# A change to a kernel

A Trainium2 kernel in raw Bass. Each change is traced through the code before it is run; then its result is given, and at the end why.

## The inputs

From the reference program:

~~~python
kernel_name = 'mk_adaln_ffn_d2_seqx_r8_3f1e5d'
~~~

The reference program's inputs, by name, type and shape:

~~~text
x: float32 [64, 32, 512]
itok_B_78_3631: int32 [64]
itok_B_2_6: int32 [64]
L0_cond_log_dt: float32 [32]
L0_cond_C: float32 [32, 64, 2]
L0_cond_log_A_real: float32 [32, 64]
L0_cond_A_imag: float32 [32, 64]
L0_cond_D: float32 [32]
L0_ffn_w1: float32 [1792, 512]
L0_ffn_w1_scale: float32 [14, 4]
L0_ffn_w3: float32 [1792, 512]
L0_ffn_w3_scale: float32 [14, 4]
L0_ffn_w2: float32 [512, 1792]
L0_ffn_w2_scale: float32 [4, 14]
L1_cond_W_gate: float32 [1376, 512]
L1_cond_W_up: float32 [1376, 512]
L1_cond_W_down: float32 [512, 1376]
L1_cond_A_gate: float32 [1, 16, 16, 512]
L1_cond_B_gate: float32 [1, 16, 1376, 16]
L1_cond_A_up: float32 [1, 16, 16, 512]
L1_cond_B_up: float32 [1, 16, 1376, 16]
L1_cond_A_down: float32 [1, 16, 16, 1376]
L1_cond_B_down: float32 [1, 16, 512, 16]
L1_ffn_W: float32 [512, 512]
L1_ffn_b: float32 [512]
~~~

## The kernel

This version passes the check below. Parts that the changes do not touch are left out, as marked.

~~~python
from contextlib import ExitStack
import numpy as np
import concourse.bass as bass
from concourse import mybir
F32 = mybir.dt.float32
F32R = mybir.dt.float32r
BF16 = mybir.dt.bfloat16
I32 = mybir.dt.int32
ALU = mybir.AluOpType
ACT = mybir.ActivationFunctionType
AX = mybir.AxisListType
P = 128
BATCH, HEADS, L = 64, 32, 512
TOK = BATCH * HEADS
KB = L // P
NT = 4
TT = TOK // NT
HPT = HEADS // NT
# ... lines 19 to 27 left out
GT = GB * HEADS
NSTATE = 64
NA, NB = 16, 32
KROW = L + P
YD, GD = 3, 4
ON_VECTOR = (3, 7, 11, 13, 15)
MAGIC = float(3 << 22)
LN2_HI, LN2_LO = 0.693359375, -2.12194440e-4
# ... lines 36 to 41 stand in the diff
    shape[dim] = n
    return ap.to_broadcast(shape)
def build(nc, x_t, par, d_row, length, idx, w0, sc0, w1, tab_a, tab_l, tab_bd, wq, bias, rowbase, out):
    with ExitStack() as top:
        scope = [top]
        def sb(name, shape, dt=F32):
            return scope[0].enter_context(nc.sbuf_tensor(name, shape, dt))
        def sem(name):
            return top.enter_context(nc.semaphore(name))
        krev = [nc.dram_tensor(n, (HEADS, KROW), F32, kind="Internal").ap() for n in ("krev_hi", "krev_lo")]
        ps_gu = [top.enter_context(nc.psum_tensor(f"ps_gu{i}", [P, 512], F32))[:] for i in range(3)]
        ps_d = top.enter_context(nc.psum_tensor("ps_d", [P, 4, 512], F32))
        ps_t = top.enter_context(nc.psum_tensor("ps_t", [P, 512], F32))
# ... lines 55 to 67 left out
        a_hi = sb("a_hi", [P, KB, TOK], F32R)
        a_lo = sb("a_lo", [P, KB, TOK], F32R)
        gu_hi = sb("gu_hi", [P, 2, 2, KB, P], F32R)
# ... lines 71 to 75 left out
        dn_hi = sb("dn_hi", [P, 2, L], F32R)
        dn_lo = sb("dn_lo", [P, 2, L], F32R)
        raw = sb("raw", [P, 2, 3, L])
        with ExitStack() as state_space:
            scope[0] = state_space
            par_sb = sb("par_sb", [P, 4, HEADS])
            e3 = sb("e3", [P, 3, HEADS])
            sm = [sb(f"sm{i}", [P, HEADS]) for i in range(8)]
            nri = sb("nri", [P, 2, HEADS])
# ... lines 85 to 91 stand in the diff
        scope[0] = top
        s_act = sb("s_act", [P, 2, TT])
        h_hi = sb("h_hi", [P, 2, TT], F32R)
        h_lo = sb("h_lo", [P, 2, TT], F32R)
# ... lines 96 to 107 left out
        s_chain = sem("s_chain")
# ... lines 109 to 111 left out
            if not (isinstance(n, int) and n == 0):
                eng.wait_ge(s, n)
        def mm3(pe, out_ap, st_hi, st_lo, mv_hi, mv_lo, start, stop, skip=False):
            pe.matmul(out_ap, st_hi, mv_hi, start=start, stop=False, skip_group_check=skip)
# ... lines 116 to 121 stand in the diff
        s_sc0, s_xh, s_xl = sem("s_sc0"), sem("s_xh"), sem("s_xl")
        s_grid, s_sin, s_theta, s_trig, s_sf, s_kp, s_kh, s_kl, s_kz = (sem(n) for n in (
            "s_grid", "s_sin", "s_theta", "s_trig", "s_sf", "s_kp", "s_kh", "s_kl", "s_kz"))
        s_kw = [sem(f"s_kw{t}") for t in range(NT)]
        s_step, s_pw, s_mag, s_plink, s_den = (sem(n) for n in ("s_step", "s_pw", "s_mag", "s_plink", "s_den"))
        s_raw0, s_wsc, s_whg, s_wlg, s_whd, s_wld = ([sem(f"{n}{f}") for f in range(2)] for n in (
            "s_raw0_", "s_wsc", "s_whg", "s_wlg", "s_whd", "s_wld"))
        s_conv, s_cmul, s_yhi, s_ylo = sem("s_conv"), sem("s_cmul"), sem("s_yhi"), sem("s_ylo")
        s_g, s_u, s_silu, s_mul, s_hh, s_hl, s_d = ([sem(f"{n}{f}") for f in range(2)] for n in (
            "s_g", "s_u", "s_silu", "s_mul", "s_hh", "s_hl", "s_d"))
        s_ev, s_evk, s_x1h, s_x1l = sem("s_ev"), sem("s_evk"), sem("s_x1h"), sem("s_x1l")
        s_wall, s_wsum, v_zero = sem("s_wall"), sem("s_wsum"), sem("v_zero")
        c_a, c_tr, c_ah, c_al, c_tp, c_tm, c_th, c_tl = ([sem(f"{n}{i}") for i in range(2)] for n in (
            "c_a", "c_tr", "c_ah", "c_al", "c_tp", "c_tm", "c_th", "c_tl"))
        r_l, r_lt, r_turn = sem("r_l"), sem("r_lt"), sem("r_turn")
        r_bh, r_bl, r_bl0, r_adh, r_adl = sem("r_bh"), sem("r_bl"), sem("r_bl0"), sem("r_adh"), sem("r_adl")
        r_tdm, r_tdh, r_tdl = sem("r_tdm"), sem("r_tdh"), sem("r_tdl")
        r_bd, r_bdh, r_bdl, q_bd = sem("r_bd"), sem("r_bdh"), sem("r_bdl"), sem("q_bd")
        q_td, q_tev = sem("q_td"), sem("q_tev")
        e_b, e_cc, e_qm, e_wp, e_wm, e_wq, e_ss, e_am, e_rt, e_cl, e_qb, e_tp, e_qt = (sem(n) for n in (
            "e_b", "e_cc", "e_qm", "e_wp", "e_wm", "e_wq", "e_ss", "e_am", "e_rt", "e_cl", "e_qb", "e_tp", "e_qt"))
        e_w = [sem(f"e_w{i}") for i in range(2)]
        e_zf, e_xs, e_xt, e_y, e_yb, e_gb, e_op, e_od, e_out = (sem(n) for n in (
            "e_zf", "e_xs", "e_xt", "e_y", "e_yb", "e_gb", "e_op", "e_od", "e_out"))
        ss, am, ra, cc, dq = (sb(n, [P, NSUB]) for n in ("ss", "am", "ra", "cc", "dq"))
        with ExitStack() as layer0:
            scope[0] = layer0
            scale0 = sb("scale0", [P, NF0, 12])
            cmask = sb("cmask", [P, KB, BATCH])
            toep_hi = sb("toep_hi", [P, HPT, L], F32R)
            toep_lo = sb("toep_lo", [P, HPT, L], F32R)
            with ExitStack() as lengths:
                scope[0] = lengths
                len_i = sb("len_i", [P, BATCH], I32)
                len_f = sb("len_f", [P, BATCH])
                pos = sb("pos", [P, KB, BATCH])
# ... lines 158 to 163 stand in the diff
            pow2 = sb("pow2", [P, 9])
            lgrid = sb("lgrid", [P, 64])
            shift = sb("shift", [P, 64])
            dm = sb("dm", [1, 2, HPT, NB])
            onehot = sb("onehot", [1, NA])
            zero = sb("zero", [HEADS, P])
            k_hi = sb("k_hi", [NA, 2, HPT, NB], F32R)
            k_lo = sb("k_lo", [NA, 2, HPT, NB], F32R)
            with ExitStack() as tables:
                scope[0] = tables
                theta = sb("theta", [P, HPT, 64])
                trig = sb("trig", [P, 2, HPT, 64])
# ... lines 176 to 184 left out
        pk = ps_d[0:NA, :, 0:HPT * NB].rearrange("a t (h b) -> a t h b", b=NB)
        a_hi4, a_lo4, acc4 = by_head(a_hi), by_head(a_lo), by_head(acc)
        x1b4 = x1b[:].rearrange("p k (b h) -> p k h b", h=HEADS)
        conv_bank = (ps_t[:], ps_gu[2])
# ... lines 189 to 240 left out
            return lr_raw[:, :, f * 2 * P:(f + 1) * 2 * P]
        def gather(pool, dst, table, group):
            return pool.indirect_dma_start(out=dst, out_offset=None, in_=table,
                                           in_offset=bass.IndirectOffsetOnAxis(ap=group, axis=0))
# ... lines 245 to 253 stand in the diff
                sp.dma_start(scale0[:].rearrange("p f c -> p (f c)"),
                             bass.AP(tensor=sc0.tensor, offset=0, ap=[[0, P], [1, NF0 * 12]])).then_inc(s_sc0, 16)
                for f in range(2):
                    sp.dma_start(raw[:, f].rearrange("p a n -> p (a n)"), w0[f]).then_inc(s_raw0[f], 16)
                sp.wait_ge(s_grid, 1)
                for i in range(2):
                    sp.dma_start(krev[i][:, L:KROW], zero[:]).then_inc(s_kz, 16)
# ... lines 261 to 280 stand in the diff
                for t in range(2, NT):
                    sp.dma_start(x_tile(acc, t), x_tile(x_t, t)).then_inc(s_x[t], 16)
                def weights(c):
                    for f in range(2):
                        sp.wait_ge(s_wlg[f], c)
                        sp.wait_ge(s_wld[f], c)
                        sp.dma_start(raw[:, f].rearrange("p a n -> p (a n)"),
                                     w0[bass.ds(c * 2 + f, 1)].rearrange("a p n -> p (a n)")).then_inc(s_raw0[f], 16)
                weights(1)
                sp.dma_start(rowb[:], rowbase).then_inc(s_rb, 16)
                with nc.allow_non_contiguous_dma(reason="512 small integers"):
                    for b in range(GB):
                        sp.dma_start(ixr[b * RANK:(b + 1) * RANK, :],
                                     bass.AP(tensor=idx.tensor, offset=b, ap=[[0, RANK], [GB, NG]])).then_inc(s_ix, 16)
# ... lines 295 to 297 left out
                sp.wait_ge(s_sf, 3 * NT)
# ... lines 299 to 301 left out
                for f in range(2):
                    sp.wait_ge(s_wlg[f], NC0)
                    sp.wait_ge(s_wld[f], NC0)
                    sp.dma_start(raw[:, f].rearrange("p a n -> p (a n)"), w1[f]).then_inc(s_raw0[f], 16)
                with sp.Fori(NC0, CL) as c:
                    for f in range(2):
                        sp.wait_ge(s_wlg[f], c + 1)
                        sp.wait_ge(s_wld[f], c + 1)
                        sp.dma_start(raw[:, f].rearrange("p a n -> p (a n)"),
                                     w1[bass.ds(c * 2 + (2 + f - 2 * NC0), 1)].rearrange("a p n -> p (a n)")).then_inc(s_raw0[f], 16)
# ... lines 312 to 319 left out
                sp.dma_start(bias_sb, bass.AP(tensor=bias.tensor, offset=0, ap=[[0, P], [1, L]])).then_inc(e_b, 16)
# ... lines 321 to 325 left out
            def _(pool):
# ... lines 327 to 330 left out
                pool.memset(shift[:], 0.0).then_inc(s_plink, 1)
                for k in range(9):
                    pool.memset(pow2[:, k:k + 1], float(1 << k))
                pool.memset(zero[:], 0.0).then_inc(s_grid, 1)
                pool.memset(dm[:], 0.0)
                pool.memset(onehot[:], 0.0).then_inc(s_grid, 1)
                pool_chain[0] += 1
                pool.wait_ge(s_plink, pool_chain[0])
                pool.memset(shift[:, 0:NA], 0.25)
                pool.memset(shift[0:64, 2 * NA:64], 0.25).then_inc(s_plink, 1)
                pool_chain[0] += 1
                pool.iota(pos[:], [[P, KB], [0, BATCH]], base=P - 1, channel_multiplier=-1,
                          allow_small_or_imprecise_dtypes=True).then_inc(s_grid, 1)
                def link(ins):
# ... lines 345 to 368 stand in the diff
                    if t >= 2:
                        pool.wait_ge(s_sf, 3 * (t - 1))
                    pool.memset(mg[:, :, NA - 1:NA], 1.0)
                    link(pool.memset(mg[:, :, NA + NB - 1:NA + NB], 1.0))
                    for e, first, doublings in ((NA + NB, 0, 5), (NA, 5, 4)):
                        for k in range(doublings):
                            n = 1 << k
# ... lines 376 to 392 stand in the diff
                lm = lmask[:].rearrange("p (b h) -> p b h", h=HEADS)
                pool.affine_select(out=lm, in_=lm, compare_op=ALU.is_ge, fill=0.0, base=0,
                                   pattern=[[-RANK, GB], [0, HEADS]], channel_multiplier=1).then_inc(s_grid, 1)
                pool.wait_ge(s_grid, 5)
                pool.affine_select(out=lm, in_=lm, compare_op=ALU.is_ge, fill=0.0, base=RANK - 1,
                                   pattern=[[RANK, GB], [0, HEADS]], channel_multiplier=-1).then_inc(s_grid, 1)
# ... lines 399 to 406 left out
                pool.tensor_scalar(ixr[:], ixr[:], float(RANK), 0.0, ALU.mult, ALU.add).then_inc(r_row, 1)
                pool.wait_ge(r_row, 1)
                pool.tensor_tensor(rows0[:], ixr[:], rowb[:], ALU.add).then_inc(r_row, 1)
                pool.tensor_tensor(rows[:], ixr[:], rowb[:], ALU.add).then_inc(r_row, 1)
# ... lines 411 to 448 left out
                def x_sums(first, end):
                    for s in range(first, end):
# ... lines 451 to 455 left out
                        pool.tensor_tensor(x_sum[s % 3].rearrange("p (k n) -> p k n", k=KB), a_hi[:, :, sl].bitcast(F32),
                                           a_lo[:, :, sl].bitcast(F32), ALU.add).then_inc(e_xs, 1)
# ... lines 458 to 468 left out
                for s in range(NSUB):
# ... lines 470 to 473 left out
                    pool.tensor_tensor(z[:, s], z[:, s], gb[:, s % GD], ALU.add).then_inc(e_op, 1)
            @block.tensor
            def _(pe):
                def state_sums(t):
                    pe.wait_ge(s_sf, 3 * (t + 1))
                    pe.matmul(pk[:, t], onehot[:], dm[:, t % 2], start=True, stop=True)
                    for h in range(HPT):
# ... lines 481 to 491 stand in the diff
                        if q == 1 and t:
                            pe.wait_ge(s_silu[1], t)
                        for i in range(2):
                            hh = 2 * q + i
                            for d in range(KB):
                                lags = slice(L - P * (d + 1), L - P * d)
                                h = t * HPT + hh
                                last = mm3(pe, bank[:, i, d:KB, :], toep_hi[:, hh, lags], toep_lo[:, hh, lags],
                                           a_hi4[:, 0:KB - d, h, :], a_lo4[:, 0:KB - d, h, :],
                                           start=(d == 0), stop=True, skip=True)
                        last.then_inc(s_conv, 1)
                def chunk(c, first, last_chunk):
                    for t in range(NT):
                        m = c * NT + t
                        if first:
                            pe.wait_ge(s_ylo, 4 * (t + 1))
                        for f in range(2):
# ... lines 509 to 518 left out
                                pe.wait_ge(s_silu[0], m + 1)
                            elif not (first and t == 0):
                                pe.wait_ge(s_mul[0], m)
                            for k in range(KB):
                                mv = (a_hi[:, k, t * TT:(t + 1) * TT], a_lo[:, k, t * TT:(t + 1) * TT])
# ... lines 524 to 536 stand in the diff
                            if t == 0:
                                pe.wait_ge(s_wld[f], c + 1)
                            pe.wait_ge(s_hl[f], m + 1)
                            if f == 0 and not (first and t == 0):
                                pe.wait_ge(s_ev, m)
                            for k in range(KB):
                                last = mm3(pe, ps_d[:, k], dn_hi[:, f, k * P:(k + 1) * P], dn_lo[:, f, k * P:(k + 1) * P],
                                           h_hi[:, f], h_lo[:, f], start=(f == 0), stop=(f == 1), skip=True)
                            last.then_inc(s_d[f], 1)
                def first_group(u):
# ... lines 547 to 551 left out
                        pe.wait_ge(s_silu[1], M1)
                    for j in range(2 * KB):
                        last = pe.transpose(first_bank[u][j // KB][:, (j % KB) * P:(j % KB + 1) * P],
                                            ar_raw[:, u, j * P:(j + 1) * P], ident_f[:])
# ... lines 556 to 562 stand in the diff
                    chunk(c, False, False)
                chunk(NC0 - 1, False, True)
                def transposes(u, n):
                    pe.wait_ge(c_a[u], n * 16 + 16)
# ... lines 567 to 570 left out
                def pair(i, last_pair):
                    for u in range(2):
                        first = isinstance(i, int) and i == 0
# ... lines 574 to 735 left out
                x_rows(3)
                products(3, 7)
                quantised(3)
                products(7, NSUB)
# ... lines 740 to 747 stand in the diff
                        act.wait_ge(s_sf, 3 * (t - 1))
                    act.activation(trig[:, t % 2], theta[:], ACT.Sin, scale=TWO_PI).then_inc(s_trig, 1)
                def x_high(t):
                    act.wait_ge(s_x[t], 16)
# ... lines 752 to 781 stand in the diff
                        for f in range(2):
                            act.wait_ge(s_g[f], m + 1)
                            if not (first and t == 0):
                                act.wait_ge(s_hl[f], m)
                            act.activation(s_act[:, f], ps_gu[G_BANK[f]], ACT.Silu).then_inc(s_silu[f], 1)
                            act.wait_ge(s_mul[f], m + 1)
                            if not (first and t == 0):
                                act.wait_ge(s_d[f], m)
                            act.activation(h_hi[:, f], s_act[:, f], ACT.Copy).then_inc(s_hh[f], 1)
                            if t == NT - 1:
                                if last_chunk:
                                    act.wait_ge(s_raw0[f], 16 * (NC0 + 1))
                                else:
                                    act.wait_ge(s_wsc[f], c + 2)
                                act.wait_ge(s_u[f], m + 1)
                                act.activation(gu_hi[:, f].rearrange("p a k n -> p (a k n)"),
                                               raw[:, f, 0:2].rearrange("p a n -> p (a n)"), ACT.Copy).then_inc(s_whg[f], 1)
                        if first and t == 0:
                            kernel_high(2)
                            kernel_high(3)
                        if first and t + 1 < NT:
                            conv_high(t + 1)
                        if first and t + 2 < NT:
                            x_high(t + 2)
                        if last_chunk and t == NT - 1:
                            for u in range(2):
                                act.wait_ge(c_tr[u], 1)
                                for w in range(2):
                                    ins = act.activation(ar_hi[:, u, w * KB:(w + 1) * KB].rearrange("p k n -> p (k n)"),
                                                         first_bank[u][w], ACT.Copy)
                                ins.then_inc(c_ah[u], 1)
                        if t == NT - 1:
                            for f in range(2):
                                act.wait_ge(s_d[f], m + 1)
                                act.activation(dn_hi[:, f], raw[:, f, 2], ACT.Copy).then_inc(s_whd[f], 1)
# ... lines 817 to 820 left out
                def x1_high(g):
                    act.activation(x_group(a_hi, g), x_group(x1b, g), ACT.Copy).then_inc(s_x1h, 1)
# ... lines 823 to 826 left out
                def split(u, n):
                    act.wait_ge(c_tr[u], n + 1)
                    past(act, c_tp[u], n)
                    act.activation(ar_hi[:, u].rearrange("p k n -> p (k n)"), a_bank[u], ACT.Copy).then_inc(c_ah[u], 1)
                def pair(i, last_pair):
                    for u in range(2):
                        first = isinstance(i, int) and i == 0
# ... lines 834 to 836 left out
                        act.activation(t_hi[:, :, bass.ds(i * (2 * GT) + u * GT, GT)],
                                       tm[:, u].rearrange("p (a n) -> p a n", a=2), ACT.Copy).then_inc(c_th[u], 1)
                        if not last_pair:
                            at = bass.ds(i * (2 * GT) + (2 + u) * GT, GT)
                            act.activation(a_hi[:, :, at], x1b[:, :, at], ACT.Copy).then_inc(s_x1h, 1)
# ... lines 842 to 978 left out
            def _(dve):
                def link(ins):
                    chain[0] += 1
                    ins.then_inc(s_chain, 1)
                    dve.wait_ge(s_chain, chain[0])
                def ts(o, i, a, b, op0, op1=None):
                    link(dve.tensor_scalar(o, i, a, b, op0, op1) if op1 is not None
                         else dve.tensor_scalar(o, i, a, None, op0))
                def tt(o, i, j, op):
                    link(dve.tensor_tensor(o, i, j, op))
                def stt(o, i, s, j, op0, op1):
                    link(dve.scalar_tensor_tensor(out=o, in0=i, scalar=s, in1=j, op0=op0, op1=op1))
                def exp32(o, i, n):
                    xc, k, r, p = (t[:, 0:n] for t in tmp)
                    ki = kint[:, 0:n]
                    ts(xc, i, -87.0, 88.0, ALU.max, ALU.min)
                    ts(k, xc, LOG2E, MAGIC, ALU.mult, ALU.add)
                    ts(k, k, MAGIC, None, ALU.subtract)
                    stt(r, k, -LN2_HI, xc, ALU.mult, ALU.add)
                    stt(r, k, -LN2_LO, r, ALU.mult, ALU.add)
                    ts(p, r, 1.0 / 5040, None, ALU.mult)
                    for c in (1.0 / 720, 1.0 / 120, 1.0 / 24, 1.0 / 6, 0.5, 1.0):
# ... lines 1001 to 1017 stand in the diff
                scale_1 = kint[:, 0:HEADS].bitcast(F32)
                tt(t0, tmp[3][:, 0:HEADS], scale_1, ALU.mult)
                stt(em, scale_1, -1.0, t0, ALU.add, ALU.add)
                dve.wait_ge(s_den, 1)
                link(dve.reciprocal(den, den))
                dve.wait_ge(s_sin, 2)
                sn, sh = trig_small[0], trig_small[1]
# ... lines 1025 to 1038 left out
                def state_tables(t):
                    hs = slice(t * HPT, (t + 1) * HPT)
                    tg, mg, st, fm = trig[:, t % 2], mag[:, t % 2], S[:, t % 2], Fm[:, t % 2]
                    dve.wait_ge(s_trig, t + 1)
                    if t >= 2:
                        dve.wait_ge(s_kp, t - 1)
                    tt(st, bc(c1[:, hs], 2, NA), tg[:, :, 0:NA], ALU.mult)
                    tt(S2[:], bc(c2[:, hs], 2, NA), tg[:, :, NA:2 * NA], ALU.mult)
                    tt(st, st, S2[:], ALU.add)
                    dve.wait_ge(s_mag, t + 1)
                    dve.tensor_tensor(st, st, mg[:, :, 0:NA], ALU.mult).then_inc(s_sf, 1)
# ... lines 1050 to 1058 stand in the diff
                    dve.tensor_tensor(x_tile(a_lo, t), x_tile(acc, t), x_tile(a_hi, t).bitcast(F32), ALU.subtract).then_inc(s_xl, 1)
# ... lines 1060 to 1084 stand in the diff
                    j = 4 * t + q
                    h0 = t * HPT + 2 * q
                    dve.wait_ge(s_yhi, j + 1)
# ... lines 1088 to 1105 stand in the diff
                    dve.tensor_tensor(x_group(a_lo, g), x_group(x1b, g), x_group(a_hi, g).bitcast(F32),
                                      ALU.subtract).then_inc(s_x1l, 1)
                def chunk(c, first, last_chunk):
                    for t in range(NT):
                        m = c * NT + t
                        for f in range(2):
                            dve.wait_ge(s_u[f], m + 1)
                            dve.wait_ge(s_silu[f], m + 1)
                            dve.tensor_tensor(s_act[:, f], s_act[:, f], ps_gu[U_BANK[f]], ALU.mult).then_inc(s_mul[f], 1)
                            dve.wait_ge(s_hh[f], m + 1)
                            if not (first and t == 0):
                                dve.wait_ge(s_d[f], m)
                            dve.tensor_tensor(h_lo[:, f], s_act[:, f], h_hi[:, f].bitcast(F32), ALU.subtract).then_inc(s_hl[f], 1)
                            if t == NT - 1:
                                dve.wait_ge(s_whg[f], c + 2)
                                dve.tensor_tensor(gu_lo[:, f].rearrange("p a k n -> p (a k n)"),
                                                  raw[:, f, 0:2].rearrange("p a n -> p (a n)"),
                                                  gu_hi[:, f].rearrange("p a k n -> p (a k n)").bitcast(F32),
                                                  ALU.subtract).then_inc(s_wlg[f], 1)
                        if first and t == 0:
                            kernel_low(2)
                            kernel_low(3)
                        if first and t + 1 < NT:
                            masked(t + 1)
                        if first and t + 2 < NT:
                            x_low(t + 2)
                        if t == 1 and not last_chunk:
                            for f in range(2):
                                dve.wait_ge(s_raw0[f], c * 16 + 32)
                                w = raw[:, f].rearrange("p a (k n) -> p (a k) n", n=P)
                                sc = scale0[:, bass.ds(c * 2 + (2 + f), 1)].rearrange("p a c -> p (a c)")
                                dve.tensor_tensor(w, w, bc(sc, 2, P), ALU.mult).then_inc(s_wsc[f], 1)
                        if last_chunk and t == NT - 1:
                            for u in range(2):
                                dve.wait_ge(c_ah[u], 1)
                                for w in range(2):
                                    sl = slice(w * KB, (w + 1) * KB)
                                    ins = dve.tensor_tensor(ar_lo[:, u, sl].rearrange("p k n -> p (k n)"), first_bank[u][w],
# ... lines 1144 to 1147 left out
                        hs = slice(t * HPT, (t + 1) * HPT)
                        if last_chunk and t == NT - 1:
                            for b, n in ((0, GB), (GB, GB), (2 * GB, BATCH - 2 * GB)):
                                sl = slice(b, b + n)
                                dve.tensor_tensor(x1b4[:, :, hs, sl], acc4[:, :, hs, sl], ps_heads[:, :, :, sl],
                                                  ALU.add).then_inc(s_evk if n == GB else s_ev, 1)
# ... lines 1154 to 1156 left out
                        elif last_chunk:
                            dve.tensor_tensor(x1b4[:, :, hs], acc4[:, :, hs], ps_heads, ALU.add).then_inc(s_ev, 1)
                        else:
                            dve.tensor_tensor(x_tile(acc, t), x_tile(acc, t), ps_d[:], ALU.add).then_inc(s_ev, 1)
                        if t == NT - 1:
                            for f in range(2):
# ... lines 1163 to 1170 stand in the diff
                dve.wait_ge(s_id, 2)
                dve.tensor_copy(ident_b[:], ident_f[:]).then_inc(s_id, 1)
                dve.wait_ge(s_wall, 16)
                dve.tensor_reduce(wsum[:], w_all[:], AX.X, ALU.add, apply_absolute_value=True).then_inc(s_wsum, 1)
# ... lines 1175 to 1177 left out
                def split(u, n):
                    dve.wait_ge(c_ah[u], n + 1)
                    dve.tensor_tensor(ar_lo[:, u].rearrange("p k n -> p (k n)"), a_bank[u],
                                      ar_hi[:, u].rearrange("p k n -> p (k n)").bitcast(F32), ALU.subtract).then_inc(c_al[u], 1)
                def pair(i, last_pair):
                    for u in range(2):
                        first = isinstance(i, int) and i == 0
# ... lines 1185 to 1188 left out
                        dve.tensor_tensor(tm[:, u].rearrange("p (a n) -> p a n", a=2), t_bank[u],
                                          bc(lmask[:], 1, 2), ALU.mult).then_inc(c_tm[u], 1)
                        dve.wait_ge(c_th[u], i + 1)
                        at = bass.ds(i * (2 * GT) + u * GT, GT)
                        dve.tensor_tensor(t_lo[:, :, at], tm[:, u].rearrange("p (a n) -> p a n", a=2),
                                          t_hi[:, :, at].bitcast(F32), ALU.subtract).then_inc(c_tl[u], 1)
                        if not last_pair:
                            ahead = bass.ds(i * (2 * GT) + (2 + u) * GT, GT)
                            dve.wait_ge(s_x1h, 2 * i + (u + 3))
                            dve.tensor_tensor(a_lo[:, :, ahead], x1b[:, :, ahead], a_hi[:, :, ahead].bitcast(F32),
                                              ALU.subtract).then_inc(s_x1l, 1)
# ... lines 1200 to 1203 left out
                def link(ins):
                    chain[0] += 1
                    ins.then_inc(s_chain, 1)
                    dve.wait_ge(s_chain, chain[0])
# ... lines 1208 to 1220 left out
                def td_add(t, r):
                    dve.wait_ge(q_td, r + 2)
                    ts = td[:, t * TT:(t + 1) * TT]
                    dve.tensor_tensor(ts, ts, ps_t[:], ALU.add).then_inc(q_tev, 1)
                def b_split(n):
                    for f in range(2):
                        dve.wait_ge(r_bh, n + f + 1)
                        ins = dve.tensor_tensor(b_lo[:, f], b_rows(f), b_hi[:, f].bitcast(F32), ALU.subtract)
# ... lines 1229 to 1410 left out
~~~

## The check

Each version is built for the chip and then run in the instruction-level simulator with its race detector on. The run must end, and the outputs must be finite and agree with the reference within bounds. A version can fail by a data race, a semaphore race, a deadlock, NaN or inf, wrong values, a read of memory that it has not written, or a refusal by the build. The simulator fills memory that was never written with NaN and refuses most reads of bytes that still belong to an earlier tile. The race detector takes semaphore waits and drains, with what follows from them, as order. Queue order serves between TensorE's matmuls and transposes, except in the row-tile case below; on another engine it does not order a compute instruction's write after an earlier compute instruction's read, whatever the distance. It also counts as data races, when nothing orders them, two engines on one PSUM bank and 32-partition quadrant, reads included; two matmuls from different row tiles of one tiling mode into one bank and quadrant; and two Pool instructions in which different Q7 cores both read or both write the same 16 partitions, the cores being counted from each operand's start partition. A wait on an engine's compute instruction covers its earlier compute instructions. Most reads of SBUF or PSUM bytes last written under another tensor's name are refused, padding included.

## Change 1, to the kernel above

~~~diff
--- before.py
+++ after.py
@@ -36,6 +36,7 @@
 LOG2E = 1.4426950408889634
 TWO_PI = 6.283185
 EPS = 1e-5
+BUSY = 14
 def bc(ap, dim, n):
     ap = ap.unsqueeze(dim)
     shape = list(ap.shape)
@@ -85,7 +86,6 @@
             wri = sb("wri", [P, 2, HEADS])
             prod = sb("prod", [P, 2, 2, HEADS])
             pin = sb("pin", [P, 9, HEADS])
-            pw = sb("pw", [P, 9, HEADS])
             tmp = [sb(f"tmp{i}", [P, 9 * HEADS]) for i in range(4)]
             kint = sb("kint", [P, 9 * HEADS], I32)
             trig_small = (sb("sin1", [P, HEADS])[:], sb("sin2", [P, HEADS])[:])
@@ -116,6 +116,7 @@
             pe.matmul(out_ap, st_hi, mv_lo, start=False, stop=False, skip_group_check=skip)
             return pe.matmul(out_ap, st_lo, mv_hi, start=False, stop=stop, skip_group_check=skip)
         s_par, s_drow, s_len, s_ix, s_rb, s_id = (sem(n) for n in ("s_par", "s_drow", "s_len", "s_ix", "s_rb", "s_id"))
+        s_par2, s_kf, s_th, s_tl = (sem(n) for n in ("s_par2", "s_kf", "s_th", "s_tl"))
         r_row, r_next = sem("r_row"), sem("r_next")
         s_x = [sem(f"s_x{t}") for t in range(NT)]
         s_T = [sem(f"s_T{q}") for q in range(4)]
@@ -158,6 +159,9 @@
             scope[0] = layer0
             ytmp = sb("ytmp", [P, 2, 2, KB * BATCH])
             coef = [sb(f"coef{i}", [P, HEADS]) for i in range(2)]
+            turns = sb("turns", [P, HEADS])
+            pw = sb("pw", [P, 9, HEADS])
+            k_f = sb("k_f", [NA, HPT, NB])
             drow = sb("drow", [1, HEADS])
             ixr = sb("ixr", [P, NG], I32)
             rowb = sb("rowb", [P, NG], I32)
@@ -245,9 +249,9 @@
         with nc.Block() as block:
             @block.sync
             def _(sp):
-                sp.dma_start(e3[:, 2], par[:, 2]).then_inc(s_par, 16)
                 sp.dma_start(par_sb[:, 0:2], par[:, 0:2]).then_inc(s_par, 16)
-                sp.dma_start(par_sb[:, 2:4], par[:, 3:5]).then_inc(s_par, 16)
+                sp.dma_start(e3[:, 2], par[:, 2]).then_inc(s_par2, 16)
+                sp.dma_start(par_sb[:, 2:4], par[:, 3:5]).then_inc(s_par2, 16)
                 sp.dma_start(x_tile(acc, 0), x_tile(x_t, 0)).then_inc(s_x[0], 16)
                 sp.dma_start(drow[:], d_row).then_inc(s_drow, 16)
                 sp.dma_start(len_i[:], bass.AP(tensor=length.tensor, offset=0, ap=[[0, P], [1, BATCH]])).then_inc(s_len, 16)
@@ -261,20 +265,26 @@
                 def kernel_rows(t):
                     hs = slice(t * HPT, (t + 1) * HPT)
                     for s_half, half, dst in ((s_kh, k_hi, krev[0]), (s_kl, k_lo, krev[1])):
-                        sp.wait_ge(s_half, t + 1)
+                        sp.wait_ge(s_half, t)
                         sp.dma_start(dst[hs, 0:L].rearrange("h (a b) -> a h b", b=NB), half[:, t % 2].bitcast(F32)).then_inc(s_kw[t], 16)
+                def first_toeplitz():
+                    sp.wait_ge(s_kf, 1)
+                    sp.dma_start(krev[0][0:HPT, 0:L].rearrange("h (a b) -> a h b", b=NB), k_f[:]).then_inc(s_kw[0], 16)
+                    sp.wait_ge(s_kw[0], 16)
+                    sp.wait_ge(s_kz, 32)
+                    for q in range(4):
+                        sp.dma_start(toep_lo[:, 2 * q:2 * q + 2].bitcast(F32),
+                                     bass.AP(tensor=krev[0].tensor, offset=2 * q * KROW,
+                                             ap=[[1, P], [KROW, 2], [1, L]])).then_inc(s_T[q], 16)
                 def toeplitz(t):
                     sp.wait_ge(s_kw[t], 32)
                     for q in range(4):
-                        if t:
-                            sp.wait_ge(s_conv, 4 * (t - 1) + q + 1)
+                        sp.wait_ge(s_conv, 4 * (t - 1) + q + 1)
                         for i, dst in enumerate((toep_hi, toep_lo)):
                             sp.dma_start(dst[:, 2 * q:2 * q + 2].bitcast(F32),
                                          bass.AP(tensor=krev[i].tensor, offset=(t * HPT + 2 * q) * KROW,
                                                  ap=[[1, P], [KROW, 2], [1, L]])).then_inc(s_T[q], 16)
-                kernel_rows(0)
-                sp.wait_ge(s_kz, 32)
-                toeplitz(0)
+                first_toeplitz()
                 sp.dma_start(x_tile(acc, 1), x_tile(x_t, 1)).then_inc(s_x[1], 16)
                 kernel_rows(1)
                 toeplitz(1)
@@ -345,24 +355,10 @@
                     pool_chain[0] += 1
                     ins.then_inc(s_plink, 1)
                     pool.wait_ge(s_plink, pool_chain[0])
-                def ts(o, i, a, b, op0, op1=None):
-                    link(pool.tensor_scalar(o, i, a, b, op0, op1) if op1 is not None
-                         else pool.tensor_scalar(o, i, a, 0.0, op0, ALU.add))
                 def tt(o, i, j, op):
                     link(pool.tensor_tensor(o, i, j, op))
                 dt, ea, ai_in = e3[:, 0], e3[:, 1], e3[:, 2]
-                r0, den, d2 = sm[3][:], sm[4][:], sm[5][:]
-                def angles(t):
-                    hs = slice(t * HPT, (t + 1) * HPT)
-                    if t:
-                        pool.wait_ge(s_trig, t)
-                    if t >= 2:
-                        pool.wait_ge(s_sf, 3 * (t - 1))
-                    rnd = trig[:, t % 2]
-                    tt(theta[:], bc(r0[:, hs], 2, 64), bc(lgrid[:], 1, HPT), ALU.mult)
-                    tt(theta[:], theta[:], bc(shift[:], 1, HPT), ALU.add)
-                    ts(rnd, theta[:], MAGIC, MAGIC, ALU.add, ALU.subtract)
-                    pool.tensor_tensor(theta[:], theta[:], rnd, ALU.subtract).then_inc(s_theta, 1)
+                den, d2 = sm[4][:], sm[5][:]
                 def magnitudes(t):
                     hs = slice(t * HPT, (t + 1) * HPT)
                     mg = mag[:, t % 2]
@@ -376,17 +372,12 @@
                             tt(mg[:, :, e - 2 * n:e - n], mg[:, :, e - n:e], bc(pw[:, first + k, hs], 2, n), ALU.mult)
                     pool.sem_inc(s_mag, 1)
                 pool.wait_ge(s_step, 1)
-                angles(0)
                 tt(den, ea, ea, ALU.mult)
                 tt(d2, ai_in, ai_in, ALU.mult)
                 tt(den, den, d2, ALU.add)
                 pool.tensor_scalar(den, den, 0.5, 0.0, ALU.mult, ALU.add).then_inc(s_den, 1)
-                angles(1)
                 pool.wait_ge(s_pw, 1)
-                magnitudes(0)
-                magnitudes(1)
-                for t in range(2, NT):
-                    angles(t)
+                for t in range(NT):
                     magnitudes(t)
                 pool.memset(lmask[:], 0.5).then_inc(s_grid, 1)
                 pool.wait_ge(s_grid, 4)
@@ -481,11 +472,23 @@
                         last = pe.matmul(pk[:, t, h, :], S[:, t % 2, h, :], Fm[:, t % 2, h, :], start=False, stop=True,
                                          skip_group_check=True)
                     last.then_inc(s_kp, 1)
+                def busy_array():
+                    pe.wait_ge(s_xh, 1)
+                    pe.wait_ge(s_kw[0], 16)
+                    for k in range(BUSY):
+                        pe.matmul(ps_gu[0], a_hi[:, k % KB, 0:P], a_hi[:, k % KB, 0:TT], start=True, stop=True)
                 def conv(t):
                     pe.wait_ge(s_xl, t + 1)
                     for q in range(4):
                         j = 4 * t + q
-                        pe.wait_ge(s_T[q], 32 * (t + 1))
+                        if t == 0 and q == 2:
+                            state_sums(1)
+                        if t == 1 and q >= 2:
+                            state_sums(q)
+                        if t:
+                            pe.wait_ge(s_T[q], 32 * t + 16)
+                        else:
+                            pe.wait_ge(s_tl, q + 1)
                         bank = conv_bank[q % 2].rearrange("p (i k b) -> p i k b", i=2, k=KB)
                         if j >= 2:
                             pe.wait_ge(s_cmul, j - 1)
@@ -524,13 +527,10 @@
                                 last = mm3(pe, ps_gu[U_BANK[f]], gu_hi[:, f, 1, k], gu_lo[:, f, 1, k], *mv,
                                            start=(k == 0), stop=(k == KB - 1))
                             last.then_inc(s_u[f], 1)
-                        if first and t == 0:
-                            for n in range(2, NT):
-                                state_sums(n)
                         if first and t + 1 < NT:
                             conv(t + 1)
                         if first and t == 0:
-                            pe.wait_ge(s_kl, NT)
+                            pe.wait_ge(s_kl, NT - 1)
                         for f in range(2):
                             if last_chunk and t == NT - 1:
                                 first_group(f)
@@ -556,7 +556,7 @@
                     last.then_inc(c_tr[u], 1)
                 pe.wait_ge(s_grid, 2)
                 state_sums(0)
-                state_sums(1)
+                busy_array()
                 conv(0)
                 chunk(0, True, False)
                 with pe.Fori(1, NC0 - 1) as c:
@@ -740,8 +740,8 @@
             @block.scalar
             def _(act):
                 act.wait_ge(s_step, 1)
-                act.activation(trig_small[0], sm[3][:], ACT.Sin, scale=TWO_PI).then_inc(s_sin, 1)
-                act.activation(trig_small[1], sm[3][:], ACT.Sin, scale=TWO_PI / 2).then_inc(s_sin, 1)
+                act.activation(trig_small[0], turns[:], ACT.Sin, scale=TWO_PI).then_inc(s_sin, 1)
+                act.activation(trig_small[1], turns[:], ACT.Sin, scale=TWO_PI / 2).then_inc(s_sin, 1)
                 def sines(t):
                     act.wait_ge(s_theta, t + 1)
                     if t >= 2:
@@ -752,30 +752,34 @@
                     act.activation(x_tile(a_hi, t), x_tile(acc, t), ACT.Copy).then_inc(s_xh, 1)
                 def kernel_high(t):
                     act.wait_ge(s_kp, t + 1)
-                    if t >= 2:
-                        act.wait_ge(s_kw[t - 2], 32)
+                    if t == 3:
+                        act.wait_ge(s_kw[1], 32)
                     act.activation(k_hi[:, t % 2], pk[:, t], ACT.Copy).then_inc(s_kh, 1)
-                sines(0)
-                x_high(0)
-                sines(1)
-                kernel_high(0)
-                sines(2)
-                kernel_high(1)
-                sines(3)
-                for f in range(2):
-                    act.wait_ge(s_wsc[f], 1)
-                    act.activation(gu_hi[:, f].rearrange("p a k n -> p (a k n)"),
-                                   raw[:, f, 0:2].rearrange("p a n -> p (a n)"), ACT.Copy).then_inc(s_whg[f], 1)
-                    act.activation(dn_hi[:, f], raw[:, f, 2], ACT.Copy).then_inc(s_whd[f], 1)
                 def conv_high(t):
                     for q in range(4):
                         h0 = t * HPT + 2 * q
                         act.wait_ge(s_cmul, 4 * t + q + 1)
                         act.activation(a_hi4[:, :, h0:h0 + 2].rearrange("p k h b -> p h k b"),
                                        ytmp[:, q % 2].rearrange("p h (k b) -> p h k b", k=KB), ACT.Copy).then_inc(s_yhi, 1)
+                sines(0)
+                x_high(0)
+                sines(1)
+                act.wait_ge(s_kp, 1)
+                act.activation(k_f[:], pk[:, 0], ACT.Copy).then_inc(s_kf, 1)
+                for f in range(2):
+                    act.wait_ge(s_wsc[f], 1)
+                    act.activation(gu_hi[:, f].rearrange("p a k n -> p (a k n)"),
+                                   raw[:, f, 0:2].rearrange("p a n -> p (a n)"), ACT.Copy).then_inc(s_whg[f], 1)
+                    for q in (2 * f, 2 * f + 1):
+                        act.wait_ge(s_T[q], 16)
+                        act.activation(toep_hi[:, 2 * q:2 * q + 2], toep_lo[:, 2 * q:2 * q + 2].bitcast(F32),
+                                       ACT.Copy).then_inc(s_th, 1)
+                    act.activation(dn_hi[:, f], raw[:, f, 2], ACT.Copy).then_inc(s_whd[f], 1)
                 conv_high(0)
+                kernel_high(1)
                 x_high(1)
-                act.wait_ge(s_mag, NT)
+                sines(2)
+                sines(3)
                 def chunk(c, first, last_chunk):
                     for t in range(NT):
                         m = c * NT + t
@@ -1001,17 +1005,33 @@
                         stt(p, p, c, r, ALU.add, ALU.mult)
                     ts(ki, k, 127.0, float(1 << 23), ALU.add, ALU.mult)
                     stt(o, p, 1.0, ki.bitcast(F32), ALU.add, ALU.mult)
-                dve.wait_ge(s_par, 48)
+                dve.wait_ge(s_par, 16)
                 exp32(e3[:, 0:2].rearrange("p a h -> p (a h)"), par_sb[:, 0:2].rearrange("p a h -> p (a h)"), 2 * HEADS)
                 dt, ea, ai_in = e3[:, 0], e3[:, 1], e3[:, 2]
-                ar, ai, ut, r0, den, d2, em, t0 = (t[:] for t in sm)
+                ar, ai, ut, _, den, d2, em, t0 = (t[:] for t in sm)
+                r0 = turns[:]
                 c1, c2 = coef[0][:], coef[1][:]
+                dve.wait_ge(s_par2, 32)
                 tt(ai, ai_in, dt, ALU.mult)
                 ts(ut, ai, 0.15915494309189535, None, ALU.mult)
                 ts(r0, ut, MAGIC, MAGIC, ALU.add, ALU.subtract)
                 dve.tensor_tensor(r0, ut, r0, ALU.subtract).then_inc(s_step, 1)
+                def angles(t):
+                    hs = slice(t * HPT, (t + 1) * HPT)
+                    rnd = trig[:, t % 2]
+                    if t:
+                        dve.wait_ge(s_trig, t)
+                    if t >= 2:
+                        dve.wait_ge(s_sf, 3 * (t - 1))
+                    tt(theta[:], bc(r0[:, hs], 2, 64), bc(lgrid[:], 1, HPT), ALU.mult)
+                    tt(theta[:], theta[:], bc(shift[:], 1, HPT), ALU.add)
+                    ts(rnd, theta[:], MAGIC, MAGIC, ALU.add, ALU.subtract)
+                    dve.tensor_tensor(theta[:], theta[:], rnd, ALU.subtract).then_inc(s_theta, 1)
                 stt(ar, ea, -1.0, dt, ALU.mult, ALU.mult)
                 dve.wait_ge(s_grid, 1)
+                dve.wait_ge(s_plink, 2)
+                dve.wait_ge(s_step, 1)
+                angles(0)
                 tt(pin[:], bc(ar, 1, 9), bc(pow2[:], 2, HEADS), ALU.mult)
                 exp32(pw[:].rearrange("p a h -> p (a h)"), pin[:].rearrange("p a h -> p (a h)"), 9 * HEADS)
                 dve.sem_inc(s_pw, 1)
@@ -1050,9 +1070,9 @@
                     dve.tensor_copy(dm[:, t % 2, :, NB - 1], drow[:, hs]).then_inc(s_sf, 1)
                     dve.tensor_tensor(fm, tg[:, :, 2 * NA:64], mg[:, :, NA:NA + NB], ALU.mult).then_inc(s_sf, 1)
                 def kernel_low(t):
-                    dve.wait_ge(s_kh, t + 1)
-                    if t >= 2:
-                        dve.wait_ge(s_kw[t - 2], 32)
+                    dve.wait_ge(s_kh, t)
+                    if t == 3:
+                        dve.wait_ge(s_kw[1], 32)
                     dve.tensor_tensor(k_lo[:, t % 2], pk[:, t], k_hi[:, t % 2].bitcast(F32), ALU.subtract).then_inc(s_kl, 1)
                 def x_low(t):
                     dve.wait_ge(s_xh, t + 1)
@@ -1060,25 +1080,21 @@
                 dve.wait_ge(s_drow, 16)
                 dve.wait_ge(s_grid, 2)
                 link(dve.memset(onehot[:, NA - 1:NA], 1.0))
-                state_tables(0)
-                state_tables(1)
-                kernel_low(0)
-                x_low(0)
-                kernel_low(1)
-                dve.wait_ge(s_len, 16)
-                link(dve.tensor_copy(len_f[:], len_i[:]))
-                dve.wait_ge(s_grid, 3)
-                link(dve.tensor_tensor(cmask[:], pos[:], bc(len_f[:], 1, KB), ALU.is_lt))
-                dve.wait_ge(s_sc0, 16)
-                for f in range(2):
+                def first_scale(f):
                     dve.wait_ge(s_raw0[f], 16)
                     w = raw[:, f].rearrange("p a (k n) -> p (a k) n", n=P)
                     dve.tensor_tensor(w, w, bc(scale0[:, f], 2, P), ALU.mult).then_inc(s_wsc[f], 1)
-                def first_weights(f):
+                def first_toeplitz_low(q):
+                    dve.wait_ge(s_th, q + 1)
+                    pair = toep_lo[:, 2 * q:2 * q + 2]
+                    dve.tensor_tensor(pair, pair.bitcast(F32), toep_hi[:, 2 * q:2 * q + 2].bitcast(F32),
+                                      ALU.subtract).then_inc(s_tl, 1)
+                def first_gate_up_low(f):
                     dve.wait_ge(s_whg[f], 1)
                     dve.tensor_tensor(gu_lo[:, f].rearrange("p a k n -> p (a k n)"), raw[:, f, 0:2].rearrange("p a n -> p (a n)"),
                                       gu_hi[:, f].rearrange("p a k n -> p (a k n)").bitcast(F32),
                                       ALU.subtract).then_inc(s_wlg[f], 1)
+                def first_down_low(f):
                     dve.wait_ge(s_whd[f], 1)
                     dve.tensor_tensor(dn_lo[:, f], raw[:, f, 2], dn_hi[:, f].bitcast(F32), ALU.subtract).then_inc(s_wld[f], 1)
                 def low_half(t, q):
@@ -1088,18 +1104,19 @@
                     hv = a_hi4[:, :, h0:h0 + 2].rearrange("p k h b -> p h k b").bitcast(F32)
                     dve.tensor_tensor(a_lo4[:, :, h0:h0 + 2].rearrange("p k h b -> p h k b"),
                                       ytmp[:, q % 2].rearrange("p h (k b) -> p h k b", k=KB), hv, ALU.subtract).then_inc(s_ylo, 1)
+                def mask(t, q):
+                    j = 4 * t + q
+                    dve.wait_ge(s_conv, j + 1)
+                    if j >= 2:
+                        dve.wait_ge(s_yhi, j - 1)
+                        dve.wait_ge(s_ylo, j - 1)
+                    dve.tensor_tensor(ytmp[:, q % 2], conv_bank[q % 2].rearrange("p (i n) -> p i n", i=2),
+                                      bc(cmask[:].rearrange("p k b -> p (k b)"), 1, 2), ALU.mult).then_inc(s_cmul, 1)
                 def masked(t):
                     for q in range(4):
-                        dve.wait_ge(s_conv, 4 * t + q + 1)
-                        if 4 * t + q >= 2:
-                            dve.wait_ge(s_yhi, 4 * t + q - 1)
-                            dve.wait_ge(s_ylo, 4 * t + q - 1)
-                        dve.tensor_tensor(ytmp[:, q % 2], conv_bank[q % 2].rearrange("p (i n) -> p i n", i=2),
-                                          bc(cmask[:].rearrange("p k b -> p (k b)"), 1, 2), ALU.mult).then_inc(s_cmul, 1)
+                        mask(t, q)
                         if q:
                             low_half(t, q - 1)
-                        if t == 0 and q < 2:
-                            first_weights(q)
                     low_half(t, 3)
                 def x1_low(g):
                     dve.wait_ge(s_x1h, g + 1)
@@ -1163,8 +1180,37 @@
                                 dve.wait_ge(s_whd[f], c + 2)
                                 dve.tensor_tensor(dn_lo[:, f], raw[:, f, 2], dn_hi[:, f].bitcast(F32),
                                                   ALU.subtract).then_inc(s_wld[f], 1)
-                masked(0)
+                state_tables(0)
+                x_low(0)
+                angles(1)
+                dve.wait_ge(s_len, 16)
+                link(dve.tensor_copy(len_f[:], len_i[:]))
+                dve.wait_ge(s_grid, 3)
+                link(dve.tensor_tensor(cmask[:], pos[:], bc(len_f[:], 1, KB), ALU.is_lt))
+                dve.wait_ge(s_sc0, 16)
+                first_scale(0)
+                first_toeplitz_low(0)
+                state_tables(1)
+                first_toeplitz_low(1)
+                first_scale(1)
+                first_gate_up_low(0)
+                mask(0, 0)
+                first_toeplitz_low(2)
+                mask(0, 1)
+                first_toeplitz_low(3)
+                low_half(0, 0)
+                kernel_low(1)
+                first_gate_up_low(1)
+                mask(0, 2)
+                low_half(0, 1)
+                mask(0, 3)
+                low_half(0, 2)
+                low_half(0, 3)
+                for f in range(2):
+                    first_down_low(f)
+                angles(2)
                 x_low(1)
+                angles(3)
                 for n in range(2, NT):
                     state_tables(n)
                 chunk(0, True, False)
~~~

### Trace

1. The hunks in order.
 - `BUSY = 14` is added.
 - `pw` moves from the state scope to `layer0`, beside new `turns` and `k_f`.
 - New semaphores: `s_par2`, `s_kf`, `s_th`, `s_tl`.
 - SP: the parameter loads are split over `s_par` and `s_par2`. `kernel_rows` waits on `t` instead of `t + 1`. `first_toeplitz` loads `toep_lo` from `krev[0]` only.
 - Pool: `angles` and `ts` leave; the magnitudes run in one loop.
 - PE: `busy_array` is added on `ps_gu[0]`, `state_sums(1..3)` move into `conv`, and the `s_T`/`s_tl` and `s_kl` thresholds change.
 - ACT: the sines read `turns`; `k_f` and the `toep_hi` copies are added; `kernel_high(0)` goes; `kernel_high(1)` and `sines(2)`, `sines(3)` come after `conv_high(0)`.
 - DVE: `angles` arrives, the `s_kh` waits change, `masked` is cut into `mask`, and the prologue is re-interleaved.

2. Parameters. `dve.wait_ge(s_par, 16)` covers the only DMA still on `s_par`. `dve.wait_ge(s_par2, 32)` needs both DMAs there in full, ahead of `ai_in`. Pool reads `e3[:, 2]` after `s_step`, which DVE raises after that wait. ACT reads `turns` after `s_step`, and `turns` is written under that name by the subtract that raises it. The new buffers add 128 + 1152 + 1024 bytes per partition to the layer scope. The other sizes are partly left out, so no total can be formed, and the growth is small.

3. `angles` on DVE. Does it read `lgrid` and `shift` before Pool has finished them? The printed Pool lines raise `s_plink` at the first `shift` memset and again at the last, and DVE has `dve.wait_ge(s_plink, 2)`. The `lgrid` write lies in left-out lines. For the last `shift` memset the wait is sufficient on the printed count. `theta` is rewritten for t=1 only after `s_trig` reaches 1, so the sine has read it. The dependent DVE steps go through `link`, which waits on `s_chain`. For t=0 `dve.wait_ge(s_step, 1)` covers `r0`. No hole is seen.

4. First Toeplitz block. PE `state_sums(0)` writes `pk[:, 0]`, ACT waits `s_kp` 1 and copies to `k_f`, `s_kf` reaches 1, and SP stores it and waits `s_kw[0]` 16, a full DMA count. `s_kz` 32 covers the padding. The four loads read columns up to 127 + 511 = 638 of KROW = 640. ACT waits `s_T[q]` 16 and writes `toep_hi`; DVE waits `s_th` q+1 and writes the remainder over `toep_lo` in place; PE waits `s_tl` q+1. For t=1 PE wants 32 + 16 = 48 = 16 + 2·16, and for t=3 it wants 112 = 16 + 3·32. Both agree. The reload for t=1 waits `s_conv` q+1, and that PE work itself waited `s_tl`, so the DVE write precedes it.

5. `busy_array`. It waits `s_xh` 1, so the tile-0 part of `a_hi` has been written. It writes `ps_gu[0]` with `start=True`, before the real gate matmuls on the same engine. `conv_high(0)` later overwrites `a_hi`, but it waits `s_cmul`, which follows `s_conv`, whose matmuls come after these on PE. The Trainium skill's TensorE page states that matmuls complete in program order, so the reads are covered. ACT reading `pk[:, 0]` while PE writes `pk[:, 1]` uses another `ps_d` bank (each index of the second axis is 512 fp32, 2 KiB).

6. Can PE pass `state_sums(1)` inside `conv(0)` at q=2? It needs `s_sf` 6, from `state_tables(0)` and `state_tables(1)`. DVE issues `state_tables(1)` after `first_toeplitz_low(0)`, before any mask. It needs `s_trig` 2 (ACT `sines(1)`, early) and `s_mag` 2 (Pool, no new dependency). That closes: PE goes on to q=2 once `s_tl` is 3 and `s_cmul` is 1.

7. ACT's weight loop against DVE. `s_wsc[0]` comes from `first_scale(0)`. ACT then makes `s_th` 1 and 2. DVE passes `first_toeplitz_low(0)`, `state_tables(1)`, `first_toeplitz_low(1)` and `first_scale(1)`, so `s_wsc[1]` becomes 1. ACT continues with f=1, giving `s_th` 3 and 4. `first_gate_up_low(0)` needs `s_whg[0]` 1, already raised. ACT reaches `conv_high(0)`.

8. The kernel thresholds. `kernel_high(0)` is gone, so `s_kh` gets one increment each from t=1, 2, 3. `kernel_low(t)` waits `s_kh` t, `kernel_rows(t)` waits t, and PE's `s_kl` wait is NT - 1 = 3. The counts match. Slot 1 is reused at t=3, guarded by `s_kw[1]` 32; slot 0 is first used at t=2. The counts are sound, but where are the increments issued?

9. DVE prologue by hand from `mask(0, 0)`:
 - `mask(0, 0)`: waits `s_conv` 1, makes `s_cmul` 1.
 - `first_toeplitz_low(2)`, then `mask(0, 1)`: `s_cmul` 2.
 - `first_toeplitz_low(3)`.
 - `low_half(0, 0)`: waits `s_yhi` 1, met by ACT's q=0 trip.
 - `kernel_low(1)`: `dve.wait_ge(s_kh, t)` with t=1, so `s_kh` must be 1.
 - Only after that come `first_gate_up_low(1)`, `mask(0, 2)` and `mask(0, 3)`.

10. ACT by hand from `conv_high(0)`. Its trips have `act.wait_ge(s_cmul, 4 * t + q + 1)`: 1, 2, 3, 4. Trips q=0 and q=1 pass. Trip q=2 needs `s_cmul` 3, raised only by `mask(0, 2)`. `kernel_high(1)`, with `.then_inc(s_kh, 1)`, is the line after `conv_high(0)`, so it cannot issue until all four trips have.

11. Is there another source for `s_kh` 1 or `s_cmul` 3? The `k_f` copy increments `s_kf`, not `s_kh`. `kernel_high(2)` and `kernel_high(3)` sit in ACT's chunk 0, later still. Every printed `s_cmul` increment is in `mask`, on DVE. In the earlier code `kernel_high(0)` and `kernel_high(1)` ran before `conv_high(0)`, so the old `kernel_low(1)` had no such dependence. Each engine meets its waits in its own instruction stream, so neither later instruction can overtake. The cycle is DVE at `s_kh` ≥ 1 → ACT `kernel_high(1)` → ACT at `s_cmul` ≥ 3 → DVE `mask(0, 2)` → DVE still at `s_kh` ≥ 1.

12. The other engines cannot break it. PE's `state_sums(1)` raises `s_kp` to 2, but ACT is not at that wait. SP stops at `kernel_rows(1)` on `s_kh` 1. PE at conv q=3 has `s_cmul` 2 and stops afterwards for lack of further masks. Pool contributes nothing to either semaphore.

13. Ranking. Steps 2 to 7 show no race, unwritten read or illegal operand reached earlier. The wait cycle of steps 9 to 11 holds on every schedule, since it rests on program order on two engines and two semaphores. The forecast is a deadlock, with DVE held in `kernel_low(1)` and ACT in the third trip of `conv_high(0)`.

Verdict before the run: it deadlocks (chance of passing: 2 in 100).

### Result

The version deadlocked.

~~~text
DeadlockException: Deadlock detected!
simulate(): machine quiescent with 11 timeline(s) still parked — deadlock:
  Core 0: ACT waits for DVE, DVE waits for ACT.
  The program has branches, so an instruction said to be still to come may never run.
  Core 0: ACT is stuck at I-3577 (Activation, kernel.py:762): s_cmul (Sem155) is 2 and must be >= 3. DVE I-4466 (TensorTensor, kernel.py:1113) would add 1, but comes 3 instructions after I-4460, where DVE is stuck; 13 more instructions would add to it.
  Core 0: DVE is stuck at I-4460 (TensorTensor, kernel.py:1076): s_kh (Sem130) is 0 and must be >= 1. ACT I-3581 (Activation, kernel.py:757) would add 1, but comes 2 instructions after I-3577, where ACT is stuck; 2 more instructions would add to it.
  Core 0: SP is stuck at I-74 (DMACopy, kernel.py:269): s_kh (Sem130) is 0 and must be >= 1. ACT I-3581 (Activation, kernel.py:757) would add 1, but comes 2 instructions after I-3577, where ACT is stuck; 2 more instructions would add to it.
  Core 0: PE is stuck at I-756 (EventSemaphore, just befo
~~~

## Trying a fix

Steps 9 to 11 found it: DVE I-4460 waits for `s_kh` 1, ACT I-3577 for `s_cmul` 3. The same slip follows: PE at `conv(1)`, q=2, needs `s_cmul` 5 before `state_sums(3)`, while `masked(1)` sits behind `kernel_low(3)`. Both orders need mending.

~~~diff
--- before.py
+++ after.py
@@ -484,6 +484,7 @@
                         if t == 0 and q == 2:
                             state_sums(1)
-                        if t == 1 and q >= 2:
-                            state_sums(q)
+                        if t == 1 and q == 2:
+                            for n in range(2, NT):
+                                state_sums(n)
                         if t:
                             pe.wait_ge(s_T[q], 32 * t + 16)
@@ -1200,5 +1201,4 @@
                 first_toeplitz_low(3)
                 low_half(0, 0)
-                kernel_low(1)
                 first_gate_up_low(1)
                 mask(0, 2)
@@ -1207,4 +1207,5 @@
                 low_half(0, 2)
                 low_half(0, 3)
+                kernel_low(1)
                 for f in range(2):
                     first_down_low(f)
~~~

DVE now raises `s_cmul` to 4 before it needs `s_kh` 1, so ACT reaches `kernel_high(1)`. PE raises `s_kp` to 4 before it waits for `s_cmul` 5, so both remaining kernel splits precede `masked(1)`. No count or buffer size changes. The remaining risk is a fault hidden behind the deadlock: the removed `s_mag` wait, reused state memory, or the left-out SP lines. Chance of passing: 77 in 100.

The patched version passed the check.

The run confirms that the patched orders close without a race; the patched version was not run on a chip. The patch cures both cycles, but no run tested either hunk alone, so that the second cycle was real rests on the printed code. It gives up `kernel_low(1)` among the masks and `state_sums(3)` between q=2 and q=3. For the first cycle, issuing `kernel_high(1)` before ACT's third trip of `conv_high(0)` would be another place to mend.

## Why change 1 failed

The deciding rule is that each engine takes its waits in program order, so an increment that stands behind a blocked wait cannot help another engine. Before the change, ACT ran `kernel_high(1)` ahead of `conv_high(0)`, and DVE ran `kernel_low(1)` ahead of `masked(0)`.

The second cycle, which the failing run did not reach, follows the same rule and runs through three engines. On DVE `kernel_low(3)` needs ACT's `kernel_high(3)`, and that needs PE's `state_sums(3)`. The earlier code issued `state_sums(2)` and `state_sums(3)` before `conv(1)`.

A chip would hang too: the Trainium skill's hang-debugging page lists unsatisfiable semaphore waits as a cause.

The trace in hindsight. The forecast was right, and steps 9 to 11 decided it. Step 12's claim that SP stops at `kernel_rows(1)` is confirmed too.

The trace stopped short of the second cycle. Step 8 checked the `s_kh` counts and asked where the increments are issued, but the later steps followed that question only as far as `kernel_low(1)`. They did not carry it on to t=1 of the convolution.

Step 3 left the `lgrid` write open because it is in left-out lines. The patched version keeps those lines and passed the check.

To carry over. When a change interleaves stages on several engines' queues, list each engine's waits and increments in program order. From each wait, follow the increment it needs back through the waits that stand before it, across as many engines as it takes and into later trips such as t=1. Where the counts match, a wait before an increment is a fault only where this chain comes back on itself.
